# A change to a kernel

A Trainium2 kernel in raw Bass. Each change is traced through the code before it is run; then its result is given, and at the end why.

## The inputs

From the reference program:

~~~python
kernel_name = 'mk_recurrent_d2_jaxref_r8_3c6b36'
~~~

The reference program's inputs, by name, type and shape:

~~~text
L0_attn_x: float32 [4, 512, 256]
L0_attn_W_q: float32 [256, 256]
L0_attn_W_kv: float32 [256, 256]
L0_attn_W_o: float32 [256, 256]
L0_ffn_router_w: float32 [64, 256]
L0_ffn_w_gate: float32 [64, 256, 96]
L0_ffn_w_up: float32 [64, 256, 96]
L0_ffn_w_down: float32 [64, 96, 256]
L1_attn_norm_w: float32 [256]
L1_attn_wq: float32 [2048, 256]
L1_attn_wk: float32 [2048, 256]
L1_attn_wv: float32 [2048, 256]
L1_attn_wo: float32 [256, 2048]
L1_attn_qA: float32 [16, 256]
L1_attn_qB: float32 [2048, 16]
L1_attn_kA: float32 [16, 256]
L1_attn_kB: float32 [2048, 16]
L1_attn_vA: float32 [16, 256]
L1_attn_vB: float32 [2048, 16]
L1_attn_oA: float32 [16, 2048]
L1_attn_oB: float32 [256, 16]
L1_ffn_gate_w: float32 [16, 256]
L1_ffn_sgate_w: float32 [1, 256]
L1_ffn_w13: float32 [16, 352, 256]
L1_ffn_w2: float32 [16, 256, 176]
L1_ffn_shared_gate_up_w: float32 [1408, 256]
L1_ffn_shared_down_w: float32 [256, 704]
~~~

## The kernel

This version passes the check below. Parts that the changes do not touch are left out, as marked.

~~~python
from contextlib import ExitStack
import concourse.bass as bass
import numpy as np
from concourse import mybir
F32 = mybir.dt.float32
BF16 = mybir.dt.bfloat16
F16 = mybir.dt.float16
U32 = mybir.dt.uint32
I32 = mybir.dt.int32
ALU = mybir.AluOpType
ACT = mybir.ActivationFunctionType
AX = mybir.AxisListType
P = 128
T = 2048
NB, SEQ, D = 4, 512, 256
NT = T // P
# ... lines 17 to 30 left out
SCALE = DH ** -0.5
RMS_EPS = 1e-6
E1, K1, F1, FS = 16, 4, 176, 704
FC = -(-FS // P)
XT = T * K1 // P + E1
XSLOTS = XT * P
KW = P + WIN
# ... lines 38 to 40 left out
def constants():
# ... lines 42 to 46 left out
    c["iota"] = np.tile(s[None, :], (P, 1))
    c["pid"] = s[:, None]
# ... lines 49 to 64 left out
    q, k = s[:, None], np.arange(KW)[None, :] - WIN
    seen = (k <= q) & (k >= q - WIN + 1)
    c["mask_first"] = np.where(seen & (k >= 0), 0.0, -1e30)
    c["mask"] = np.where(seen, 0.0, -1e30)
    return {name: np.ascontiguousarray(a, dtype=np.float32) for name, a in c.items()}
def build(nc, io, dbg):
    ctx = ExitStack()
    with ctx:
        def sb(name, shape, dt=F32):
            return ctx.enter_context(nc.sbuf_tensor(name, shape, dt))
        def sem(name):
            return ctx.enter_context(nc.semaphore(name))
# ... lines 77 to 80 left out
        long_d = dram("long_d", (2, 4 * RANK, H1 * DH), F16)
        short_d = dram("short_d", (2, 4 * RANK, D), F16)
        wqk_d = dram("wqk_d", (NG, P, 2 * DC * 512))
        xn2_d = dram("xn2_d", (T, D))
        z1_d = dram("z1_d", (NT * K1 * P, D))
# ... lines 86 to 91 left out
        iota = sb("iota", [P, P])
        iota_bf = sb("iota_bf", [P, P], BF16)
        pid = sb("pid", [P, 1])
# ... lines 95 to 108 left out
        wvo16 = wvo[:, 0:2 * UNITS * 512].bitcast(F16).rearrange("p (u a n) -> p u a n", u=2 * UNITS, a=2)
# ... lines 110 to 115 left out
        w4 = sb("w4", [P, NT, K1])
        gate1 = sb("gate1", [P, NT])
        idx1 = sb("idx1", [P, XT], U32)
        put1 = sb("put1", [P, XT], U32)
        etab = sb("etab", [1, XT], I32)
        ARENA = 133 * 256
        arena = sb("arena", [P, ARENA])
        def flat(a):
            return a.rearrange("p a b -> p (a b)")
# ... lines 125 to 127 left out
            def take(self, parts, *shape, dt=F32):
                n = int(np.prod(shape))
                words = n if dt in (F32, U32, I32) else (n + 1) // 2
                a = arena[0:parts, self.at:self.at + words]
                self.at += words
                assert self.at <= ARENA, self.at
                if dt is not F32:
                    a = a.bitcast(dt)
                if len(shape) == 5:
                    a = a.rearrange("p (a b c d e) -> p a b c d e", a=shape[0], b=shape[1], c=shape[2], d=shape[3])
                if len(shape) == 2:
                    a = a.rearrange("p (a b) -> p a b", a=shape[0])
                if len(shape) == 3:
                    a = a.rearrange("p (a b c) -> p a b c", a=shape[0], b=shape[1])
                if len(shape) == 4:
                    a = a.rearrange("p (a b c d) -> p a b c d", a=shape[0], b=shape[1], c=shape[2])
                return a
        ps = [ctx.enter_context(nc.psum_tensor(f"ps{k}", [P, 512], F32)) for k in range(8)]
        turn = sem("turn")
        stage = sem("stage")
# ... lines 148 to 158 left out
        AHEAD = 4
        HC1 = NT * K1 // 2
        LORA_ORDER = (2, 0, 1)
        def upto(eng, s, k):
            eng.wait_ge(s, k + 1 + AHEAD)
        names = {}
        def loop_sem(name, by, per=1, cr=CR):
            s = sem(name)
# ... lines 167 to 176 left out
        consts_in, w0_in, w1_in, w0_mm = (sem(n) for n in ("consts_in", "w0_in", "w1_in", "w0_mm"))
        lora_mm, lora_add, hi_done, lo_done, wqk_out = (sem(n) for n in ("lora_mm", "lora_add", "hi_done", "lo_done", "wqk_out"))
        factors_kept, factors_in = sem("factors_kept"), sem("factors_in")
        x_in = sem("x_in")
        var_ready, std_ready, stats_ready = sem("var_ready"), sem("std_ready"), sem("stats_ready")
# ... lines 182 to 190 left out
        nrm_sq = sem("nrm_sq")
        chosen0, counted0, exp0_in, exp0_done, ohhi0_ready, table0_in, table0_mm = (
            sem(n) for n in ("chosen0", "counted0", "exp0_in", "exp0_done", "ohhi0_ready", "table0_in", "table0_mm"))
        qkn_ready = loop_sem("qkn_ready", "pool", 1, AHEAD)
        cum_ps = loop_sem("cum_ps", "pe", 1, AHEAD)
        cum_rd = loop_sem("cum_rd", "act", 1, AHEAD)
        y_ready = loop_sem("y_ready", "pool", 1, AHEAD)
        yT_ps = loop_sem("yT_ps", "pe", 1, AHEAD)
        yT_rd = loop_sem("yT_rd", "act", 1, AHEAD)
        s0_ps = loop_sem("s0_ps", "pe", 1, AHEAD)
        s0_rd = loop_sem("s0_rd", "act", 1, AHEAD)
        gathered = [sem(f"gathered{u}") for u in range(XGBUF)]
        we_in = [sem(f"we_in{u}") for u in range(WBUF)]
        xgT_ps = loop_sem("xgT_ps", "pe", 1, AHEAD)
        xgT_rd = loop_sem("xgT_rd", "act", 1, AHEAD)
        gu_ps = loop_sem("gu_ps", "pe", 1, AHEAD)
        sg_ready = loop_sem("sg_ready", "act", 1, AHEAD)
        hm_ready = loop_sem("hm_ready", "dve", 1, AHEAD)
        hmT_ps = loop_sem("hmT_ps", "pe", 1, AHEAD)
        hmT_rd = loop_sem("hmT_rd", "act", 1, AHEAD)
        y0_ps = loop_sem("y0_ps", "pe", 1, AHEAD)
        y0_rd = loop_sem("y0_rd", "dve", 1, AHEAD)
        y0_out = [sem(f"y0_out{u}") for u in range(4)]
        z_clear = sem("z_clear")
        share_ready, share_kept = sem("share_ready"), sem("share_kept")
        yg_in = [sem(f"yg_in{u}") for u in range(2)]
        mix_done, g_ready, x1_done, xn2_ready = sem("mix_done"), sem("g_ready"), sem("x1_done"), sem("xn2_ready")
# ... lines 218 to 225 stand in the diff
        swap_rd = loop_sem("swap_rd", "act", 1, AHEAD)
        cos_rd = loop_sem("cos_rd", "dve", 1, AHEAD)
        sin_done = loop_sem("sin_done", "pool", 1, AHEAD)
        rope_done = loop_sem("rope_done", "dve", 1, AHEAD)
        v_ps = loop_sem("v_ps", "pe", 1, AHEAD)
        v_rd = loop_sem("v_rd", "act", 1, AHEAD)
        sc_ps = loop_sem("sc_ps", "pe", 1, AHEAD)
        sm_done = loop_sem("sm_done", "dve", 1, AHEAD)
        pe_done = loop_sem("pe_done", "act", 1, AHEAD)
        pn_done = loop_sem("pn_done", "pool", 1, AHEAD)
        rs_done = loop_sem("rs_done", "dve", 1, AHEAD)
        pt_ps = loop_sem("pt_ps", "pe", 1, AHEAD)
        pt_rd = [loop_sem("pt_rd0", "act", 1, AHEAD), loop_sem("pt_rd1", "dve", 1, AHEAD)]
        ot_ps = loop_sem("ot_ps", "pe", 1, AHEAD)
        ot_rd = loop_sem("ot_rd", "dve", 1, AHEAD)
        ot_hi, picked = sem("ot_hi"), sem("picked")
        op_ps = loop_sem("op_ps", "pe", 1, AHEAD)
        op_rd = loop_sem("op_rd", "dve", 1, AHEAD)
        w13_in, w2_in = sem("w13_in"), sem("w2_in")
        xsT_ps = loop_sem("xsT_ps", "pe", 1, AHEAD)
        xsT_rd = loop_sem("xsT_rd", "act", 1, AHEAD)
        xs_lo = loop_sem("xs_lo", "dve", 1, AHEAD)
        gu1_ps = loop_sem("gu1_ps", "pe", 1, AHEAD)
# ... lines 249 to 254 left out
        ffn_in = sem("ffn_in")
        xb_in = [sem(f"xb_in{u}") for u in range(2)]
# ... lines 257 to 262 left out
        yr_in = [sem(f"yr_in{u}") for u in range(4)]
        sum_done, yr_used, g1_ready, fin_ready = (sem(n) for n in ("sum_done", "yr_used", "g1_ready", "fin_ready"))
        out_done = sem("out_done")
# ... lines 266 to 300 left out
        R1.at = at_ohe
        tab_rhs = R1.take(P, NC0, 2 * PAIRS, dt=BF16)
        R1.at = at_prod
        ohlo = R1.take(P, NC0, P, dt=BF16)
        R1.at = at_prod
        assert R1.at <= at_ohhi
        R1.at = at_ohhi
        mk0 = R1.take(P, NT, E0, dt=BF16)
        R1.at = at_prod
        ohs = [R1.take(P, NT, K0 // 2, E0, dt=BF16), R1.take(P, NT, K0 // 4, E0, dt=BF16)]
        R1.at = at_s2
# ... lines 312 to 315 left out
        R1.at = at_ohe
# ... lines 317 to 322 left out
        R1.at = at_prod
        NF = 4 * RANK * (H1 * DH + D) // P
        factors = R1.take(P, NF)
        factors16 = R1.take(P, 2, NF, dt=F16)
        assert R1.at <= at_ohhi
        R1.at = 127 * 256
# ... lines 329 to 331 left out
        wqk16 = R3.take(P, 2 * UNITS, 2, 512, dt=F16)
        R3.at = 0
        wqk_parts = R3.take(P, NG, 2 * DC * 512)
        R3.at = 512
        wqk_raw = R3.take(P, NG, 2, DC, 512)
        assert R3.at == 512 + 2 * UNITS * 512
        long16 = R3.take(3 * RANK, 4, H1 * DH, dt=F16)
        short16 = R3.take(3 * RANK, 4, D, dt=F16)
# ... lines 340 to 347 left out
        R6 = Region()
# ... lines 349 to 353 left out
        sm = R6.take(P, TPB, KW)
# ... lines 355 to 358 left out
        pT = R6.take(P, 2, 2 * KW)
        oT = [R6.take(P, 2, GH, SEQ, dt=F16) for _ in range(2)]
# ... lines 361 to 367 left out
        at_yg = R6.at
        yg = R6.take(P, 2, K0, D)
        th = R6.take(P, 2, D)
        R6_tail = R6_gap + 7860
        assert R6.at <= R6_tail
        R6.at = at_yg
        exA = R6.take(P, NT, E1)
        zA = R6.take(P, NT)
        sgA = R6.take(P, NT)
        idA = R6.take(P, NT, K1)
        ohA = R6.take(P, NT, K1, E1, dt=BF16)
        mkA = R6.take(P, NT, E1, dt=BF16)
        at_cnt = R6.at
        CHUNK = 8
        NCHUNK = NT * K1 // CHUNK
        ohhi1 = R6.take(P, CHUNK, XT, dt=F16)
        R6.at = at_cnt
        cnt = [R6.take(P, NT, E1) for _ in range(3)]
        rank = R6.take(P, NT, E1)
        ntl_i = R6.take(P, E1, dt=I32)
        ntl = [R6.take(P, E1) for _ in range(3)]
        dstA = R6.take(P, NT * K1)
        dstI = R6.take(P, NT * K1, dt=I32)
        loI = R6.take(P, NT * K1, dt=I32)
# ... lines 392 to 398 stand in the diff
        prodA = R6.take(P, NT, K1, E1)
        R6.at = at_prodA
# ... lines 401 to 407 stand in the diff
        idxI, idxhi, idxlo = (R6.take(P, XT, dt=I32) for _ in range(3))
        empty = R6.take(P, XT)
        R6.at = at_end
        assert R6.at <= R6_tail
        R6.at = R6_tail
        cos = R6.take(P, SEQ)
        sin = R6.take(P, SEQ)
        mask0 = R6.take(P, KW)
        mask1 = R6.take(P, KW)
        at_group = R6.at
        wqk_f = [R6.take(P, 2 * DC * 512) for _ in range(2)]
        hx_f = [R6.take(P, TPB, 2, 2, P) for _ in range(2)]
        R6.at = at_group
        wqk = [R6.take(P, 2 * DC, 2, 512, dt=F16) for _ in range(2)]
        hx = [R6.take(P, TPB, 2, 2 * D, dt=F16) for _ in range(2)]
        yg_of = [yg[:, 0], yg[:, 1], flat(hx_f[1].rearrange("p a b c d -> p (a b c) d")).rearrange("p (k d) -> p k d", k=K0),
                 wqk_f[1].rearrange("p (k d) -> p k d", k=K0)]
        R7 = Region()
        GU = DC * 2 * F1
        w13 = R7.take(P, E1, 2, GU, dt=F16)
        R7.at = 2 * GU
        w13_raw = R7.take(P, E1, DC, 2 * F1)
        w2a = R7.take(P, E1, D)
        R7.at = max(R7.at, R6_gap)
        SGU = 2 * DC
        at_sgw = R7.at
        sgw16 = R7.take(P, SGU, 2, FS, dt=F16)
        R7.at = at_sgw + FS
# ... lines 436 to 439 left out
        R7.at = at_xb
        xb16 = R7.take(P, 2, TPB, 2, DC * P, dt=F16)
# ... lines 442 to 449 left out
        yr = wv_flat.rearrange("p (u k d) -> p u k d", u=4, k=K1)
        xsT = wo_flat[:, 0:4 * D].bitcast(F16).rearrange("p (u a n) -> p u a n", u=4, a=2)
# ... lines 452 to 458 left out
        def seen(eng, s, k, per=1):
            if k >= 0:
                eng.wait_ge(s, (k + 1) * per)
# ... lines 462 to 470 left out
        FOLLOW_AT = {TPB * b + q: SUM_AT[TPB * b + TPB - 1] + 3 + q for b in range(1, NB) for q in range(TPB)}
        T0 = FOLLOW_AT[NT - 1] + 1
        CHUNK0 = T0 + 11
# ... lines 474 to 507 left out
        def _(sp):
# ... lines 509 to 514 left out
            for t, name in ((ident, "ident"), (tri, "tri"), (iota, "iota"), (pid, "pid"), (tile_id, "tile_id"), (norm_w, "norm_w")):
# ... lines 516 to 544 left out
            for n in range(4):
                sp.dma_start(z_d[n * NT * K0 // 4 * P:(n + 1) * NT * K0 // 4 * P, :].rearrange("(a p b) d -> p a (b d)", p=P, b=2),
                             zeros.unsqueeze(1).to_broadcast([P, NT * K0 // 8, 512])).then_inc(z_clear, 16)
# ... lines 548 to 568 left out
            def load_rows(t):
                if t >= TPB:
                    seen(sp, mix_done, t - 2)
                landed = xb_in if 2 <= t < TPB else yg_in
                sp.dma_start(rows_of(t), z_d[t * K0 * P:(t + 1) * K0 * P, :].rearrange("(k p) d -> p k d", p=P)).then_inc(landed[t % 2], 16)
            def store_tile(t):
                b, q = t // TPB, t % TPB
                seen(sp, xn2_ready, t)
                sp.dma_start(xn2_d[t * P:(t + 1) * P, :], s_sb[:, t]).then_inc(kept[b], 16)
                seen(sp, tr5_rd, t)
                seen(sp, h_lo, t)
                sp.dma_start(xT_d[t], hx_f[b % 2][:, q, :, 1]).then_inc(kept[b], 16)
            def load_group(n):
                if n >= 2:
                    upto(sp, proj_mm, 2 * GH * (n - 1) - 1)
# ... lines 584 to 590 left out
            seen(sp, mix_done, TPB - 1)
# ... lines 592 to 598 left out
            for h in range(NH):
# ... lines 600 to 606 left out
                if h == T0 + 20:
                    sp.wait_ge(tables_done, 1)
# ... lines 609 to 625 left out
            for u in range(4):
                sp.wait_ge(y0_out[u], 16 * (PAIRS + XT) // 4)
            def load_choices(t):
                if t >= 4:
                    seen(sp, yr_used, t - 4)
                sp.dma_start(yr[:, t % 4], z1_d[t * K1 * P:(t + 1) * K1 * P, :].rearrange("(k p) d -> p k d", p=P)).then_inc(yr_in[t % 4], 16)
# ... lines 632 to 636 left out
            for b in range(1, NB + 1):
# ... lines 638 to 640 left out
                for t in range(stored, NT if b == NB else TPB * b - 1):
                    seen(sp, fin_ready, t)
# ... lines 643 to 646 left out
        def _(pe):
# ... lines 648 to 704 left out
            for half in range(2):
                counts = ps[6 + half]
                pe.matmul(counts[:, :], tri_bf[:, :], flat(mk0[:, half * HALF:(half + 1) * HALF]), start=True, stop=False,
                          skip_group_check=True)
                for n in range(half * HALF + HALF - 1):
                    to = max(n + 1 - half * HALF, 0)
                    last = pe.matmul(counts[:, to * E0:HALF * E0], ones_bf[:, :], mk0[:, n:n + 1].to_broadcast([P, HALF - to, E0]),
                                     start=False, stop=(n == half * HALF + HALF - 2), skip_group_check=True)
# ... lines 713 to 721 left out
            def keep_clock(bank, n):
                for _ in range(n):
                    pe.matmul(ps[bank][:, :], ones_bf[:, :], ones_bf[:, :].unsqueeze(1).to_broadcast([P, 4, P]), start=True, stop=True)
# ... lines 725 to 755 left out
            def low_rank(n):
                if n == 0:
                    pe.wait_ge(factors_in, 16 * 6)
                seen(pe, lora_add, n - 1)
# ... lines 760 to 791 left out
            stage_end(pe, 3)
            def turn_rows(t, bank):
                seen(pe, xn2_ready, t)
                for k, a in ((0, hh2[:, t % 2]), (1, s_sb[:, t])):
                    for c in range(DC):
                        last = pe.transpose(ps[bank][:, (2 * k + c) * P:(2 * k + c + 1) * P], a[:, c * P:(c + 1) * P], ident[:, :])
                last.then_inc(tr5_ps, 1)
            def router(t, out):
                seen(pe, tr5_rd, t)
                for c in range(DC):
                    last = pe.matmul(out, xnT5[:, t % 2, c], gtT[:, c, :], start=(c == 0), stop=(c == DC - 1), skip_group_check=True)
                return last
            for t in range(TPB + 1):
                if t < TPB:
                    seen(pe, h_lo, t - 2)
                    turn_rows(t, t % 2)
                if t:
                    last = router(t - 1, ps[3][:, (t - 1) * (E1 + 1):t * (E1 + 1)])
            last.then_inc(lg5_ps, 1)
            def project(h):
                gg, hh, bb = h // GH % 2, h % GH, h // H1 % 2
                if hh == 0:
                    pe.wait_ge(wqk_ld[gg], 16 * (h // GH // 2 + 1))
                if h % H1 == 0:
# ... lines 816 to 822 stand in the diff
                                             start=(c == 0 and w == x), stop=(c == DC - 1 and w == 1))
                    last.then_inc(proj_mm, 1)
            def values(n, q):
                g, bb = n % NG, n // NG % 2
                if q == 0:
                    upto(pe, op_rd, 2 * n - 4)
                upto(pe, v_rd, n * TPB + q - 1)
                if g == 0:
                    seen(pe, tr5_rd, n // NG * TPB + q)
                    seen(pe, h_lo, n // NG * TPB + q)
                for c in range(DC):
                    for x, w in PARTS:
                        last = pe.matmul(ps[2][:, :], hx[bb][:, q, x, c * P:(c + 1) * P], wvo16[:, UNITS + c * NG + g, w],
                                         start=(c == 0 and w == x), stop=(c == DC - 1 and x == 1))
                last.then_inc(v_ps, 1)
            def scores(h, u):
                upto(pe, sm_done, h - 1)
                for t in tiles_at(FOLLOW_AT, h - 2):
# ... lines 841 to 851 stand in the diff
                    last = pe.matmul(ps[3 + q // 2][:, (q % 2) * KW:(q % 2 + 1) * KW], qr[:, u, q * P:(q + 1) * P],
                                     kr[:, u, q * P:q * P + KW], start=True, stop=True, skip_group_check=True)
                last.then_inc(sc_ps, 1)
            def turn_probs(h):
                upto(pe, pn_done, h)
                for half in range(2):
                    upto(pe, pt_rd[half], h - 1)
                    for q in range(2):
                        tile, at = 2 * half + q, q * KW
                        last = pe.transpose(ps[5 + half][:, at + WIN:at + KW], pp[h % 2][:, tile, P:2 * P], ident[:, :])
                        if tile:
                            last = pe.transpose(ps[5 + half][:, at:at + WIN], pp[h % 2][0:WIN, tile, 0:P], ident[0:WIN, 0:WIN])
                    last.then_inc(pt_ps, 1)
            def attend(h):
                n, gg, hh = h // GH, h // GH % 2, h % GH
                upto(pe, ot_rd, h - 1)
                if hh == 0:
                    upto(pe, op_rd, 2 * n - 1)
                upto(pe, pt_rd[0], h)
                for k in range(TPB):
                    if k == 1:
                        upto(pe, pt_rd[1], h)
                    n = min(KW, SEQ - k * P)
                    last = pe.matmul(ps[7][:, k * P:k * P + n], vv[gg][:, k, hh * DH:(hh + 1) * DH], flat(pT)[:, WIN + k * KW:WIN + k * KW + n],
                                     start=(k == 0), stop=(k == TPB - 1), skip_group_check=True)
# ... lines 877 to 896 left out
            seen(pe, lg5_rd, 0)
            scores(0, 0)
            for h in range(NH):
# ... lines 900 to 904 left out
                if h + GH < NH:
                    for t in tiles_at(FOLLOW_AT, h - 1):
                        seen(pe, tr5_rd, t)
                        seen(pe, h_lo, t)
                    if h == T0 + 3:
                        pe.wait_ge(counted_rd, 1)
# ... lines 911 to 918 left out
                if h == T0 + 2:
                    pe.wait_ge(chosen, 1)
                    upto(pe, v_rd, h + GH)
                    upto(pe, op_rd, 2 * ((h + 1) // GH) - 2)
                    pe.matmul(ps[2][:, 0:NT * E1], tri_bf[:, :], flat(mkA), start=True, stop=True)
                    pe.matmul(ps[2][:, NT * E1:2 * NT * E1], ones_bf[:, :], flat(mkA), start=True, stop=True).then_inc(counted, 1)
# ... lines 925 to 935 left out
            def shared_down(b, k, after_routed):
                t = TPB * b + k
                upto(pe, hs_ready, FC * b + FC - 1)
                if b >= 2:
                    seen(pe, sum_done, t - TPB)
                else:
                    upto(pe, ys_rd, t - TPB)
                if after_routed:
                    upto(pe, y1_rd, XT - 1)
# ... lines 945 to 992 left out
            def routed(j):
                if j + 2 < XT:
# ... lines 995 to 998 left out
                if j + 3 < XT:
                    rows_in(j + 3, (j + 3) % 4)
                if j + 2 < XT:
# ... lines 1002 to 1011 left out
            for j in range(XT):
# ... lines 1013 to 1017 left out
        def _(act):
# ... lines 1019 to 1022 left out
            def normed(t, u):
                free(act, xnT_ps, t)
                xn_stored.free(act, t, u)
                nc.scalar.activation(xn[:, u], row(x_sb[:, bass.ds(t, 1), :]), ACT.Identity,
                                     bias=nmr[:, bass.ds(t, 1)], scale=rstd[:, bass.ds(t, 1)]).then_inc(xn_ready, 1)
            def turned(t, u):
                done(act, xnT_ps, t)
                free(act, qkv_ps, t)
                nc.scalar.activation(flat(xnT[:, u]), ps[u][:, 0:D], ACT.Copy).then_inc(xnT_rd, 1)
            def qkv_out(t, u):
                done(act, qkv_ps, t)
                nc.scalar.activation(row(qkv[:, bass.ds(t, 1), :]), ps[2 + u][:, :], ACT.Copy).then_inc(qkv_rd, 1)
# ... lines 1035 to 1051 left out
            nc.scalar.activation(flat(ss), flat(ss), ACT.Sqrt).then_inc(nrm_sq, 1)
            stage_end(act, 1)
            def sum_out(t, u):
                upto(act, cum_ps, t)
                upto(act, y_ready, t - 2)
                nc.scalar.activation(cs[:, u], ps[u][:, 0:D], ACT.Copy).then_inc(cum_rd, 1)
            def spectral(b, last_batch):
                for tt in range(TPB):
# ... lines 1060 to 1062 left out
                    nc.scalar.activation(flat(yT[:, u]), ps[2 + u][:, 0:D], ACT.Copy).then_inc(yT_rd, 1)
# ... lines 1064 to 1066 left out
                    nc.scalar.activation(row(s_sb[:, bass.ds(t, 1), :]), ps[4 + u][:, 0:D], ACT.Copy, scale=0.5).then_inc(s0_rd, 1)
# ... lines 1068 to 1071 left out
            nc.scalar.activation(flat(exA0), flat(exA0), ACT.Exp)
            nc.scalar.activation(flat(ex8), flat(ex8), ACT.Exp)
# ... lines 1074 to 1078 left out
            nc.scalar.activation(tab_rhs[:, :, 0:PAIRS], ohhi, ACT.Copy, scale=pid[:, 0:1]).then_inc(table0_in, 1)
            stage_end(act, 2)
            def high_part(n):
# ... lines 1082 to 1085 left out
                nc.scalar.activation(parts[:, 0], sums[:, n % 4], ACT.Copy, scale=unit_scale(n)).then_inc(hi_done, 1)
            def rows_out(j):
                upto(act, xgT_ps, j)
                upto(act, gu_ps, j - 4)
                nc.scalar.activation(flat(xgT[:, j % 4]), ps[j % 2][:, 0:D], ACT.Copy).then_inc(xgT_rd, 1)
# ... lines 1091 to 1094 left out
            def turned_out(j):
                upto(act, hmT_ps, j)
                upto(act, y0_ps, j - 4)
                nc.scalar.activation(hmT[:, j % 4], ps[6][0:F0, 0:P], ACT.Copy).then_inc(hmT_rd, 1)
# ... lines 1099 to 1115 left out
            def half_gate(t):
                seen(act, mix_done, t)
                nc.scalar.activation(th[:, t % 2], mix[:, t % 2], ACT.Tanh, scale=0.5).then_inc(g_ready, 1)
            def roots(k, at):
                seen(act, var_ready, k)
                nc.scalar.activation(st[:, 2:4, at], st[:, 2:4, at], ACT.Sqrt).then_inc(std_ready, 1)
            def normed2(t, k):
                seen(act, stats_ready, k)
                seen(act, tr5_ps, t - 2)
                nc.scalar.activation(s_sb[:, t], x_sb[:, t], ACT.Identity, bias=nmr[:, t:t + 1], scale=rstd[:, t:t + 1])
                act.drain()
                nc.scalar.activation(hh2[:, t % 2], s_sb[:, t], ACT.Copy, scale=rms[:, t:t + 1]).then_inc(xn2_ready, 1)
            def turned_rows(t, bank):
                b, q = t // TPB, t % TPB
                seen(act, tr5_ps, t)
                if b >= 2:
                    act.wait_ge(kept[b - 2], 16 * 2 * TPB)
                nc.scalar.activation(hx[b % 2][:, q, 0], ps[bank][:, 0:2 * D], ACT.Copy, scale=UP_X)
                nc.scalar.activation(flat(xnT5[:, t % 2]), ps[bank][:, D:2 * D], ACT.Copy)
                act.drain().then_inc(tr5_rd, 1)
            half_gate(0)
            half_gate(1)
            half_gate(2)
            roots(1, slice(0, 2))
            half_gate(3)
            normed2(0, 0)
            normed2(1, 0)
            turned_rows(0, 0)
            roots(2, slice(2, TPB))
            turned_rows(1, 1)
            normed2(2, 1)
            normed2(3, 1)
            turned_rows(2, 0)
            turned_rows(3, 1)
# ... lines 1150 to 1156 stand in the diff
            def probs_out(h):
                upto(act, pt_ps, 2 * h)
                upto(act, ot_ps, h - 1)
                nc.scalar.activation(pT[:, 0, WIN:2 * KW], ps[5][:, WIN:2 * KW], ACT.Copy).then_inc(pt_rd[0], 1)
            def value_out(n, q):
                upto(act, v_ps, n * TPB + q)
                nc.scalar.activation(vv[n % 2][:, q], ps[2][:, :], ACT.Copy, scale=DOWN).then_inc(v_rd, 1)
            def output_high(h):
                n, gg, hh = h // GH, h // GH % 2, h % GH
                if hh == 0:
                    upto(act, op_ps, 2 * n - 3)
                upto(act, ot_ps, h)
                nc.scalar.activation(oT[gg][:, 0, hh], ps[7][:, :], ACT.Copy, scale=UP_X).then_inc(ot_hi, 1)
            def exponentials(h, u):
                upto(act, sm_done, h)
                upto(act, pt_ps, 2 * h - 3)
                upto(act, rs_done, h - 1)
                for q in range(TPB):
                    nc.scalar.activation(pp[u][:, q, P - WIN:2 * P], sm[:, q], ACT.Exp, bias=mn[:, q:q + 1], scale=-1.0,
                                         accum_out=rs[:, q:q + 1])
                act.drain().then_inc(pe_done, 1)
            swap(0)
            for q in range(TPB):
                value_out(0, q)
            swap(1)
            exponentials(0, 0)
            def shared_high(n):
# ... lines 1184 to 1186 left out
                nc.scalar.activation(sgw16[:, n, 0], sgw[:, n], ACT.Copy, scale=UP_W).then_inc(hi_done, 1)
            for h in range(NH):
# ... lines 1189 to 1192 left out
                elif h == NH - 2:
                    shared_high(1)
                probs_out(h)
                if h == NH - 1:
                    shared_high(3)
                if h + 1 < NH:
                    exponentials(h + 1, (h + 1) % 2)
                if h == NH - 3:
                    shared_high(0)
                if h == NH - 2:
                    shared_high(2)
                if h + GH < NH:
                    value_out(h // GH + 1, h % GH)
                output_high(h)
                for t in tiles_at(SUM_AT, h):
                    half_gate(t)
                for t in tiles_at(SUM_AT, h - 1):
                    if t % TPB == TPB - 1:
                        roots(t // TPB + 2, slice(t - TPB + 1, t + 1))
                for t in tiles_at(FOLLOW_AT, h + 1):
                    normed2(t, t // TPB + 1)
                if h == T0 + 1:
                    act.wait_ge(exp5_in, 1)
                    nc.scalar.activation(flat(exA), flat(exA), ACT.Exp)
# ... lines 1217 to 1226 stand in the diff
            def shared_gate(b, c):
                n, rows = FC * b + c, min(P, FS - c * P)
                upto(act, gus_ps, n)
                upto(act, hs_ready, n - 2)
                nc.scalar.activation(sgs[0:rows, c % 2], ps[2 * (c % 2)][0:rows, :], ACT.Silu, scale=DOWN).then_inc(sgs_ready, 1)
            for c in range(FC):
                shared_gate(0, c)
                for e in SPLIT_AFTER[c]:
                    if e == 0:
                        act.wait_ge(ffn_in, 48 + 16 * DC)
                    if e == E1 // 2:
                        act.wait_ge(w13_in, 16 * DC)
                    if e >= 2:
                        act.wait_ge(lo_done, 4 * UNITS + SGU + e - 1)
                    nc.scalar.activation(w13[:, e, 0], flat(w13_raw[:, e]), ACT.Copy, scale=UP_W).then_inc(hi_done, 1)
            def rows_out(j, u):
                upto(act, xsT_ps, j)
                upto(act, gu1_ps, j - 4)
                nc.scalar.activation(xsT[:, u, 0], ps[0][:, 0:D], ACT.Copy, scale=UP_X).then_inc(xsT_rd, 1)
            def gate_out(s_in, s_free, s_out, j, u):
                upto(act, s_in, j)
                upto(act, s_free, j - 2)
                nc.scalar.activation(sg1[:, u % 2], ps[1 + u][:, 0:F1], ACT.Silu, scale=DOWN).then_inc(s_out, 1)
            def h_out(s_in, s_free, s_out, j, u):
                upto(act, s_in, j)
                upto(act, s_free, j - 2)
                nc.scalar.activation(h1T[:, u, 0:P], ps[5][:, 0:P], ACT.Copy)
                nc.scalar.activation(h1T[0:F1 - P, u, P:2 * P], ps[5][0:F1 - P, P:2 * P], ACT.Copy)
                act.drain().then_inc(s_out, 1)
            def routed(j):
                h_out(h1T_ps, y1_ps, h1T_rd, j, j % 2)
                if j + 3 < XT:
                    rows_out(j + 3, (j + 3) % 4)
                if j + 2 < XT:
# ... lines 1261 to 1265 left out
            for j in range(XT):
                routed(j)
            def out_gate(t):
                seen(act, sum_done, t)
                seen(act, fin_ready, t - 2)
# ... lines 1271 to 1279 left out
        def _(dve):
# ... lines 1281 to 1309 left out
            nc.vector.tensor_copy(iota_bf[:, :], iota[:, :])
# ... lines 1311 to 1329 left out
            nc.vector.reciprocal(flat(ss), flat(ss))
# ... lines 1331 to 1333 left out
            nc.vector.tensor_tensor(oh_flat, iota_bf[:, 0:E0].unsqueeze(1).to_broadcast([P, NC0, E0]),
                                    idA0.unsqueeze(2).to_broadcast([P, NC0, E0]), ALU.is_equal)
# ... lines 1336 to 1342 left out
            nc.vector.tensor_tensor(exA0, lgA0, mxA0[:, :, 0:1].to_broadcast([P, NT, E0]), ALU.subtract)
            nc.vector.tensor_tensor(ex8, mxA0, mxA0[:, :, 0:1].to_broadcast([P, NT, K0]), ALU.subtract)
            nc.vector.tensor_scalar(tileA0, iota[:, :], 1.0, None, ALU.add)
# ... lines 1346 to 1352 left out
            pos = flat(pos8[:, :, :])
            nc.vector.tensor_reduce(pos, prod.rearrange("p n k e -> p (n k) e"), AX.X, ALU.add)
            dve.drain()
            nc.vector.tensor_scalar(badA0, pos, float(CAP), float(FULL), ALU.is_ge, ALU.mult)
            nc.vector.scalar_tensor_tensor(dstA0, idA0, float(CAP), pos, ALU.mult, ALU.add)
# ... lines 1358 to 1363 left out
            nc.vector.tensor_tensor(ohhi, iota_bf[:, 0:PAIRS].unsqueeze(1).to_broadcast([P, NC0, PAIRS]),
                                    hiA0.unsqueeze(2).to_broadcast([P, NC0, PAIRS]), ALU.is_equal)
            dve.drain().then_inc(ohhi0_ready, 1)
            nc.vector.tensor_tensor(ohlo, iota_bf[:, :].unsqueeze(1).to_broadcast([P, NC0, P]),
                                    loA0.unsqueeze(2).to_broadcast([P, NC0, P]), ALU.is_equal)
            nc.vector.tensor_tensor(tab_rhs[:, :, PAIRS:2 * PAIRS], ohhi, tileA0.unsqueeze(2).to_broadcast([P, NC0, PAIRS]), ALU.mult)
# ... lines 1370 to 1375 left out
            nc.vector.tensor_tensor(ex8, ex8, rz[:, :].unsqueeze(2).to_broadcast([P, NT, K0]), ALU.mult)
# ... lines 1377 to 1385 left out
            nc.vector.tensor_tensor(exA0, exA0, rz[:, :].unsqueeze(2).to_broadcast([P, NT, E0]), ALU.mult).then_inc(share_ready, 1)
# ... lines 1387 to 1389 left out
            nc.vector.tensor_scalar(tabe, ps[6][:, PAIRS:2 * PAIRS], 0.0, float(2 * NT * K0 * P), ALU.is_equal, ALU.mult)
            dve.drain()
            nc.vector.tensor_scalar(tabt, tabi, 3, None, ALU.arith_shift_right)
            nc.vector.scalar_tensor_tensor(tabp, tabi, float(P), tabf, ALU.mult, ALU.add)
            dve.drain()
            nc.vector.scalar_tensor_tensor(idx0[:, :], tabt, float(P), tabf, ALU.mult, ALU.add)
# ... lines 1396 to 1449 left out
            def finish(t):
                u = t % 2
                seen(dve, g_ready, t)
# ... lines 1453 to 1468 left out
            def scales(k, at):
                seen(dve, std_ready, k)
# ... lines 1471 to 1473 left out
            def rows_low(t, bank):
                seen(dve, tr5_rd, t)
# ... lines 1476 to 1482 left out
            summed(1)
            finish(0)
            summed(2)
            finish(1)
            dve.wait_ge(wqk_out, 16 * NG)
            nc.vector.memset(kr[:, :, 0:WIN], 0.0)
            for u in range(2):
                nc.vector.memset(pp[u][:, :, 0:P - WIN], 0.0)
            spreads(slice(0, 2))
            summed(3)
            finish(2)
            scales(1, slice(0, 2))
            finish(3)
            spreads(slice(2, TPB))
            rows_low(0, 0)
            scales(2, slice(2, TPB))
            rows_low(1, 1)
            rows_low(2, 0)
            rows_low(3, 1)
            dve.wait_ge(lg5_ps, 1)
            nc.vector.tensor_copy(flat(lgA[:, 0:TPB]), ps[3][:, 0:TPB * (E1 + 1)]).then_inc(lg5_rd, 1)
            dve.drain()
            for t in range(TPB):
# ... lines 1506 to 1513 stand in the diff
                upto(dve, sc_ps, h - 2)
                dst = qr[:, u] if s == 0 else kr[:, u, WIN:WIN + SEQ]
                nc.vector.tensor_tensor(dst, qk_c[:, s], qk_s[:, s], ALU.add).then_inc(rope_done, 1)
            def masked(h):
                upto(dve, sc_ps, h)
                upto(dve, pe_done, h - 1)
                for t in tiles_at(FOLLOW_AT, h - 2):
                    nc.vector.tensor_copy(lgA[:, t], ps[4][:, 2 * KW:2 * KW + E1 + 1])
# ... lines 1522 to 1528 stand in the diff
                                                   scale=-SCALE, scalar=3e38, op0=ALU.add, op1=ALU.min,
                                                   accum_out=mn[:, q:q + 1])
                dve.drain().then_inc(sm_done, 1)
            def inverse(h):
                upto(dve, pe_done, h)
                upto(dve, pn_done, h - 1)
                nc.vector.reciprocal(ri, rs).then_inc(rs_done, 1)
            def probs_out(h):
                upto(dve, pt_ps, 2 * h + 1)
                upto(dve, ot_ps, h - 1)
                nc.vector.tensor_copy(pT[:, 1, 0:2 * KW], ps[6][:, 0:2 * KW]).then_inc(pt_rd[1], 1)
            for h in range(2):
                cosine(h, 0)
                cosine(h, 1)
                turned(h, h, 0)
                turned(h, h, 1)
            masked(0)
            inverse(0)
            def shared_low(n):
                dve.wait_ge(hi_done, 4 * UNITS + n + 1)
                nc.vector.scalar_tensor_tensor(sgw16[:, n, 1], sgw[:, n], UP_W, sgw16[:, n, 0], ALU.mult, ALU.subtract).then_inc(lo_done, 1)
            def running(a, b, step, n):
                for _ in range(2):
                    dve.drain()
                    nc.vector.tensor_tensor(b[:, step:n], a[:, step:n], a[:, 0:n - step], ALU.add)
                    nc.vector.tensor_copy(b[:, 0:step], a[:, 0:step])
                    a, b, step = b, a, 2 * step
            def counts_out():
                dve.wait_ge(counted, 1)
                nc.vector.tensor_copy(flat(rank), ps[2][:, 0:NT * E1])
                nc.vector.tensor_copy(flat(cnt[0]), ps[2][:, NT * E1:2 * NT * E1])
# ... lines 1560 to 1570 stand in the diff
                if k == 1:
                    nc.vector.tensor_tensor(exA, lgA[:, :, 0:E1], mx5[:, :, 0:1].to_broadcast([P, NT, E1]), ALU.subtract)
                    nc.vector.tensor_tensor(w4[:, :, :], mx5[:, :, 0:K1], mx5[:, :, 0:1].to_broadcast([P, NT, K1]), ALU.subtract)
                    dve.drain().then_inc(exp5_in, 1)
                    nc.vector.tensor_copy(idA, mi5[:, :, 0:K1])
                    dve.drain()
                    for n in range(0, NT, 4):
                        nc.vector.tensor_tensor(ohA[:, n:n + 4].rearrange("p n k e -> p (n k) e"),
                                                iota_bf[:, 0:E1].unsqueeze(1).to_broadcast([P, 4 * K1, E1]),
                                                flat(idA[:, n:n + 4]).unsqueeze(2).to_broadcast([P, 4 * K1, E1]), ALU.is_equal)
                if k == 2:
                    nc.vector.tensor_tensor(mkA, ohA[:, :, 0], ohA[:, :, 1], ALU.add)
                    nc.vector.tensor_tensor(rank, ohA[:, :, 2], ohA[:, :, 3], ALU.add)
                    dve.drain()
                    nc.vector.tensor_tensor(mkA, mkA, rank, ALU.add)
                    dve.drain().then_inc(chosen, 1)
                if k == 4:
                    nc.vector.tensor_copy(flat(cnt[2]), flat(cnt[0]))
                    running(cnt[2], cnt[1], 1, NT)
                if k == 5:
                    running(cnt[2], cnt[1], 4, NT)
                    dve.drain()
                    nc.vector.tensor_scalar(ntl_i, cnt[2][:, NT - 1], float(P - 1), None, ALU.add)
                    dve.drain()
                    nc.vector.tensor_scalar(ntl_i, ntl_i, 7, None, ALU.arith_shift_right)
                if k == 6:
                    nc.vector.tensor_tensor(rank, rank, cnt[2], ALU.add)
                    nc.vector.tensor_copy(ntl[0], ntl_i)
                    nc.vector.tensor_copy(ntl[2], ntl_i)
                    running(ntl[2], ntl[1], 1, E1)
                    running(ntl[2], ntl[1], 4, E1)
                    dve.drain()
                    nc.vector.tensor_tensor(ntl[0], ntl[2], ntl[0], ALU.subtract)
                    nc.vector.tensor_tensor(rank, rank, cnt[0], ALU.subtract)
                    dve.drain()
                    nc.vector.tensor_scalar(ntl[0], ntl[0], float(P), None, ALU.mult)
                if k == 7:
                    nc.vector.tensor_tensor(etmp, iota[0:1, 0:XT].unsqueeze(2).to_broadcast([1, XT, E1]),
                                            ntl[2][0:1].unsqueeze(1).to_broadcast([1, XT, E1]), ALU.is_ge)
                    nc.vector.tensor_tensor(rank, rank, ntl[0].unsqueeze(1).to_broadcast([P, NT, E1]), ALU.add)
                    dve.drain()
                    nc.vector.tensor_reduce(etf, etmp, AX.X, ALU.add)
                    dve.drain()
                    nc.vector.tensor_scalar(etab[:, :], etf, float(E1 - 1), None, ALU.min)
                if k == 8:
                    for j in range(K1):
                        nc.vector.tensor_tensor(prodA[:, :, j], ohA[:, :, j], rank, ALU.mult)
                if k == 9:
                    nc.vector.tensor_reduce(dstA, prodA.rearrange("p n k e -> p (n k) e"), AX.X, ALU.add)
                    dve.drain()
                    nc.vector.tensor_copy(dstI, dstA)
# ... lines 1622 to 1629 stand in the diff
                    chunk(k - 10)
                if k == 10 + NCHUNK:
                    nc.vector.tensor_scalar(idxI, idxf, -float(P), 0.0, ALU.add, ALU.max)
                    nc.vector.tensor_scalar(empty, idxf, 0.0, float(2 * NT * K1 * P), ALU.is_equal, ALU.mult)
                    dve.drain()
                    nc.vector.tensor_scalar(idxhi, idxI, 9, None, ALU.arith_shift_right)
                    nc.vector.tensor_scalar(idxlo, idxI, P - 1, None, ALU.bitwise_and)
                    nc.vector.scalar_tensor_tensor(put1[:, :], idxf, -float(P), empty, ALU.add, ALU.add)
                    dve.drain()
                    nc.vector.tensor_copy(empty, idxlo)
                    dve.wait_ge(exp5_done, 1)
                    nc.vector.tensor_reduce(zA, exA, AX.X, ALU.add)
                    nc.vector.tensor_scalar(sgA, sgA, 1.0, None, ALU.add)
                    dve.drain()
                    nc.vector.reciprocal(zA, zA)
                    nc.vector.reciprocal(gate1[:, :], sgA)
                    dve.drain()
                    nc.vector.tensor_tensor(w4[:, :, :], w4[:, :, :], zA.unsqueeze(2).to_broadcast([P, NT, K1]), ALU.mult)
                    nc.vector.scalar_tensor_tensor(idx1[:, :], idxhi, float(P), empty, ALU.mult, ALU.add)
                    dve.drain().then_inc(tables_done, 1)
            for h in range(NH):
                n, gg, hh = h // GH, h // GH % 2, h % GH
                ahead = h + 2 < NH
                if ahead:
# ... lines 1654 to 1658 left out
                if h == T0 + 3:
# ... lines 1660 to 1682 left out
                if hh < GH - 1:
                    tables(h - T0)
                seen(dve, ot_hi, h)
                nc.vector.scalar_tensor_tensor(oT[gg][:, 1, hh], ps[7][:, :], UP_X, oT[gg][:, 0, hh], ALU.mult, ALU.subtract)\
                    .then_inc(ot_rd, 1)
                if hh == GH - 1:
                    for t in tiles_at(SUM_AT, h):
                        summed(t)
                    tables(h - T0)
# ... lines 1692 to 1709 left out
            for c in range(FC):
                shared_product(0, c)
                for e in SPLIT_AFTER[c]:
                    dve.wait_ge(hi_done, 4 * UNITS + SGU + e + 1)
                    nc.vector.scalar_tensor_tensor(w13[:, e, 1], flat(w13_raw[:, e]), UP_W, w13[:, e, 0], ALU.mult, ALU.subtract)\
# ... lines 1715 to 1725 left out
            def routed(j):
                if j + 3 < XT:
                    rows_low(j + 3, (j + 3) % 4)
                if j + 2 < XT:
# ... lines 1730 to 1737 left out
            for j in range(XT):
                routed(j)
            def routed_sum(t):
# ... lines 1741 to 1743 left out
                for j in range(1, K1):
# ... lines 1745 to 1753 left out
            def result(t):
                u = t % 2
                seen(dve, g1_ready, t)
# ... lines 1757 to 1773 left out
        def _(pool):
# ... lines 1775 to 1786 left out
            def normalise(t, u):
                a = row(qkv[:, bass.ds(t, 1), :]).rearrange("p (h k) -> p h k", k=HD0)
                nc.gpsimd.tensor_tensor(a, a, row(ss[:, bass.ds(t, 1), :]).unsqueeze(2).to_broadcast([P, 2 * H0, HD0]), ALU.mult)\
# ... lines 1790 to 1835 left out
            def sine(h):
                for s in range(2):
                    upto(pool, swap_rd, 2 * h + s)
                    nc.gpsimd.tensor_tensor(qk_s[:, s], qk_s[:, s], sin, ALU.mult).then_inc(sin_done, 1)
            def normalized(h, u):
                upto(pool, rs_done, h)
                a = pp[u][:, :, P - WIN:2 * P]
                nc.gpsimd.tensor_tensor(a, a, ri.unsqueeze(2).to_broadcast([P, TPB, KW]), ALU.mult).then_inc(pn_done, 1)
# ... lines 1844 to 1855 left out
            def scatter_tile(j):
                upto(pool, y1_rd, j)
                pool.indirect_dma_start(z1_d, bass.IndirectOffsetOnAxis(ap=put1[:, j:j + 1], axis=0), y1s[:, j % 4], None,
                                        bounds_check=NT * K1 * P - 1, oob_is_err=False).then_inc(y0_out[j % 4], 16)
            for j in range(4):
                gather_tile(j)
            for j in range(XT):
                if j + 4 < XT:
# ... lines 1864 to 1866 left out
            for j in range(XT - 3, XT):
# ... lines 1868 to 1896 left out
~~~

## The check

Each version is built for the chip and then run in the instruction-level simulator with its race detector on. The run must end, and the outputs must be finite and agree with the reference within bounds. A version can fail by a data race, a semaphore race, a deadlock, NaN or inf, wrong values, a read of memory that it has not written, or a refusal by the build. The simulator fills memory that was never written with NaN and refuses most reads of bytes that still belong to an earlier tile.

## Change 1, to the kernel above

~~~diff
--- before.py
+++ after.py
@@ -218,8 +218,8 @@
         tr5_ps, tr5_rd, h_lo = sem("tr5_ps"), sem("tr5_rd"), sem("h_lo")
         lg5_ps, lg5_rd = sem("lg5_ps"), sem("lg5_rd")
         kept = [sem(f"kept{b}") for b in range(NB)]
-        chosen, counted, counted_rd, exp5_in, exp5_done, chunk_in, tables_done = (
-            sem(n) for n in ("chosen", "counted", "counted_rd", "exp5_in", "exp5_done", "chunk_in", "tables_done"))
+        chosen, counted, counted_rd, exp5_in, exp5_done, tables_done = (
+            sem(n) for n in ("chosen", "counted", "counted_rd", "exp5_in", "exp5_done", "tables_done"))
         tabs_in = sem("tabs_in")
         wqk_ld = [sem(f"wqk_ld{u}") for u in range(2)]
         proj_mm = loop_sem("proj_mm", "pe", 1, AHEAD)
@@ -392,7 +392,8 @@
         hiI = R6.take(P, NT * K1, dt=I32)
         loA = R6.take(P, NT * K1)
         hiA = R6.take(P, NT * K1)
-        colA = R6.take(P, NT * K1)
+        colA = R6.take(P, CHUNK)
+        later = R6.take(P, XT)
         etf = R6.take(1, XT)
         idxf = R6.take(P, XT)
         at_prodA = R6.at
@@ -401,7 +402,6 @@
         etmp = R6.take(1, XT, E1)
         R6.at = at_prodA
         ohlo1 = R6.take(P, 2, CHUNK, P, dt=F16)
-        ohtok = R6.take(P, 2, CHUNK, XT, dt=F16)
         ohcol = R6.take(P, 2, CHUNK, XT, dt=F16)
         at_end = R6.at
         R6.at = at_prodA
@@ -816,7 +816,7 @@
                     seen(pe, tr5_rd, h // H1 * TPB + TPB - 1)
                     seen(pe, h_lo, h // H1 * TPB + TPB - 1)
                 for s in range(2):
-                    upto(pe, swap_rd, 2 * h + s - 2)
+                    upto(pe, cos_rd, 2 * h + s - 2)
                     for c in range(DC):
                         for w, x in PARTS:
                             last = pe.matmul(ps[s][:, :], wqk[gg][:, s * DC + c, w, hh * DH:(hh + 1) * DH], hx[bb][:, :, x, c * P:(c + 1) * P],
@@ -841,11 +841,9 @@
                     router(t, ps[4][:, 2 * KW:2 * KW + E1 + 1])
                 if 0 <= h - 1 - CHUNK0 < NCHUNK:
                     c = h - 1 - CHUNK0
-                    seen(pe, chunk_in, c)
+                    seen(pe, picked, c)
                     for i in range(CHUNK):
-                        pe.matmul(ps[4][:, 2 * KW:2 * KW + XT], ohlo1[:, c % 2, i], ohtok[:, c % 2, i], start=(i == 0), stop=False,
-                                  skip_group_check=True)
-                        pe.matmul(ps[4][:, 2 * KW:2 * KW + XT], ohlo1[:, c % 2, i], ohcol[:, c % 2, i], start=False, stop=(i == CHUNK - 1),
+                        pe.matmul(ps[4][:, 2 * KW:2 * KW + XT], ohlo1[:, c % 2, i], ohcol[:, c % 2, i], start=(i == 0), stop=(i == CHUNK - 1),
                                   skip_group_check=True)
                 upto(pe, rope_done, 2 * h + 1)
                 for q in range(TPB):
@@ -1150,7 +1148,7 @@
             def swap(h):
                 for s in range(2):
                     k = 2 * h + s
-                    upto(act, cos_rd, k)
+                    upto(act, proj_mm, k)
                     upto(act, rope_done, k - 2)
                     nc.scalar.activation(qk_s[0:64, s], ps[s][64:P, :], ACT.Copy)
                     nc.scalar.activation(qk_s[64:P, s], ps[s][0:64, :], ACT.Copy).then_inc(swap_rd, 1)
@@ -1217,10 +1215,6 @@
                     nc.scalar.activation(flat(w4[:, :, :]), flat(w4[:, :, :]), ACT.Exp)
                     nc.scalar.activation(sgA, lgA[:, :, E1], ACT.Exp, scale=-1.0)
                     act.drain().then_inc(exp5_done, 1)
-                if 0 <= h - T0 - 10 < NCHUNK:
-                    c = h - T0 - 10
-                    act.wait_ge(picked, c + 1)
-                    nc.scalar.activation(flat(ohtok[:, c % 2]), flat(ohhi1), ACT.Copy, scale=pid[:, 0:1]).then_inc(chunk_in, 1)
             stage_end(act, 4)
             def evacuate(dst, src):
                 nc.scalar.activation(dst, src, ACT.Copy)
@@ -1506,8 +1500,7 @@
                 best(t)
             dve.wait_ge(tabs_in, 64)
             def cosine(h, s):
-                upto(dve, proj_mm, 2 * h + s)
-                upto(dve, rope_done, 2 * h + s - 2)
+                upto(dve, swap_rd, 2 * h + s)
                 nc.vector.tensor_tensor(qk_c[:, s], ps[s][:, :], cos, ALU.mult).then_inc(cos_rd, 1)
             def turned(h, u, s):
                 upto(dve, sin_done, 2 * h + s)
@@ -1522,7 +1515,11 @@
                 if h - 1 == CHUNK0:
                     nc.vector.tensor_copy(idxf, ps[4][:, 2 * KW:2 * KW + XT])
                 if 0 < h - 1 - CHUNK0 < NCHUNK:
+                    c = h - 1 - CHUNK0
+                    nc.vector.tensor_scalar(later, ps[4][:, 2 * KW:2 * KW + XT], 0.0, float(CHUNK * P * c), ALU.is_gt, ALU.mult)
                     nc.vector.tensor_tensor(idxf, idxf, ps[4][:, 2 * KW:2 * KW + XT], ALU.add)
+                    dve.drain()
+                    nc.vector.tensor_tensor(idxf, idxf, later, ALU.add)
                 for q in range(TPB):
                     mask = mask0 if q == 0 else mask1
                     nc.vector.tensor_tensor_reduce(out=sm[:, q], in0=ps[3 + q // 2][:, (q % 2) * KW:(q % 2 + 1) * KW], in1=mask,
@@ -1560,11 +1557,10 @@
                 dve.drain().then_inc(counted_rd, 1)
             def chunk(c):
                 at = slice(CHUNK * c, CHUNK * (c + 1))
-                seen(dve, chunk_in, c - 1)
                 nc.vector.tensor_tensor(ohhi1, iota_bf[:, 0:XT].unsqueeze(1).to_broadcast([P, CHUNK, XT]),
                                         hiA[:, at].unsqueeze(2).to_broadcast([P, CHUNK, XT]), ALU.is_equal)
                 dve.drain()
-                nc.vector.tensor_tensor(ohcol[:, c % 2], ohhi1, colA[:, at].unsqueeze(2).to_broadcast([P, CHUNK, XT]), ALU.mult)
+                nc.vector.tensor_tensor(ohcol[:, c % 2], ohhi1, colA.unsqueeze(2).to_broadcast([P, CHUNK, XT]), ALU.mult)
                 nc.vector.tensor_tensor(ohlo1[:, c % 2], iota_bf[:, :].unsqueeze(1).to_broadcast([P, CHUNK, P]),
                                         loA[:, at].unsqueeze(2).to_broadcast([P, CHUNK, P]), ALU.is_equal).then_inc(picked, 1)
             def tables(k):
@@ -1622,8 +1618,9 @@
                     dve.drain()
                     nc.vector.tensor_scalar(loI, dstI, P - 1, None, ALU.bitwise_and)
                     nc.vector.tensor_scalar(hiI, dstI, 7, None, ALU.arith_shift_right)
-                    nc.vector.tensor_scalar(colA, iota[:, 0:NT * K1], 1.0, float(P), ALU.add, ALU.mult)
+                    nc.vector.tensor_scalar(colA, iota[:, 0:CHUNK], 1.0, float(P), ALU.add, ALU.mult)
                     dve.drain()
+                    nc.vector.tensor_scalar(colA, colA, pid[:, 0:1], None, ALU.add)
                     nc.vector.tensor_copy(loA, loI)
                     nc.vector.tensor_copy(hiA, hiI)
                 if 10 <= k < 10 + NCHUNK:
~~~

### Trace

1. Hunks in order.
 - `chunk_in` leaves the semaphore list.
 - `colA` shrinks from `NT * K1` to `CHUNK` words, and `later`, `[P, XT]` F32, is new in R6.
 - `ohtok` is no longer taken, so `at_end` moves.
 - `project` waits on `cos_rd` instead of `swap_rd` before reusing `ps[0]`/`ps[1]`.
 - `scores` waits on `picked`, not `chunk_in`, and runs one matmul per `i` instead of two into `ps[4][:, 2 * KW:2 * KW + XT]`.
 - `swap` waits on `proj_mm`.
 - ACT's per-chunk block with `chunk_in` is removed.
 - `cosine` waits only on `swap_rd`.
 - `masked` computes `later` and adds it to `idxf`.
 - `chunk` loses its wait, and its `ohcol` uses the whole of `colA`.
 - `colA` becomes (iota + 1) * 128 + pid over 8 columns.

2. Space. XT = 2048*4/128 + 16 = 80. Before `at_prodA` the change is -56 + 80 = +24 words. Above it, `ohlo1` is 2*8*128/2 = 1024 words and `ohcol` 640, so the end moves from 2304 to 1664 words past `at_prodA`, a net fall of 616. The overlays still fit under `at_end`: `prodA` 1024, `etmp` 1280, and `idxI`, `idxhi`, `idxlo`, `empty` 320. `CHUNK = 8` is assigned above `colA`, so the name exists.

3. Do the numbers agree? The old value for column n and partition p was (n+1)*128 + p. Now chunk c gives (i+1)*128 + p, and n = 8c + i leaves 1024*c missing.
 - The added line is `later = (ps > 0) * float(CHUNK * P * c)`, with CHUNK*P = 1024.
 - For c=0 the copy branch runs and no offset is due.
 - For c=3, i=2, p=5: 384+5 = 389, plus 3072, is 3461; the old form gives 27*128+5 = 3461.
 - For c=7, i=7, p=127: 1151+7168 = 8319; the old form gives 64*128+127 = 8319.
 - A real entry is at least 128, so `is_gt` 0 separates it from an empty slot, which sums exact zeros. Each slot receives one choice in all, so no offset is added twice.

4. Precision. `ohcol` is F16 and its largest value is 1151, below 2048, where F16 integers are exact. `ohlo1` is 0 or 1 and PSUM sums in fp32. `idxf` and `later` are F32. No rounding appears.

5. Is `colA` ready? The first `tensor_scalar` writes it, the existing `dve.drain()` follows, then the in-place add with `pid[:, 0:1]` runs. It is read in `chunk(0)` at k=10, one head later, behind `chunk`'s own drain. `pid` is loaded in the same SP loop as `iota`, which DVE already uses; the DVE wait itself is in left-out lines. A `[P, 1]` fp32 scalar is legal on VectorE. `colA` is two-dimensional, so `colA.unsqueeze(2).to_broadcast([P, CHUNK, XT])` has the right shape.

6. Is `later` safe? It is written from PSUM, then the `idxf` add runs, then `dve.drain()`, then the add of `later`. Both read-after-write pairs sit across that drain; the Trainium skill's VectorE page warns that the pipeline flush alone would not cover them. One PSUM operand per instruction is kept. `masked` has already waited `sc_ps` for h, and PE's next write of `ps[4]` in `scores(h+1)` waits `sm_done` for h, which follows these reads. No PE access overlaps.

7. Does `picked` cover both operands of the matmul? `chunk` writes `ohcol` and then `ohlo1`, the latter with `.then_inc(picked, 1)`. VectorE is strict FIFO, so `ohcol` is finished when the count moves. `seen(pe, picked, c)` asks for c+1, met only by chunk c. For c=0, chunk runs at head T0+10 and the reader is `scores(T0+12)`; for c=7, T0+17 and T0+19.

8. Slot reuse: may `chunk(c+2)` overwrite a slot PE still reads? `chunk(2)` runs at the end of DVE's head T0+12. PE read slot 0 in `scores(T0+12)`, whose `sc_ps` `masked(T0+12)` has waited on. ACT's `exponentials(h + 1, ...)` inside loop h needs `sm_done` for h+1, so `masked(h+1)` belongs to DVE's loop h and the margin is wider still. `ohhi1` is now read only by DVE, and the `dve.drain()` that ends `masked` stands between that read and the next head's rewrite, so the removed `chunk_in` wait has nothing left to protect.

9. At k=18 `idxI` and its neighbours overlay words 0 to 319 of `ohlo1` slot 0, last read by chunk 6. Chunk 7 is collected in `masked(T0+19)`, in loop T0+18 before the tail `tables`. `idxf` is complete there.

10. The reversed chain on `ps[0]`/`ps[1]`: PE raises `proj_mm`, ACT `swap` reads, `swap_rd`, DVE `cosine` reads, `cos_rd`, PE writes again. ACT and DVE reads of one bank would be a `PSUM_COLLISION`, but `upto(dve, swap_rd, 2 * h + s)` keeps them apart, the increment being on the second of two in-order ACT copies. PE's `upto(pe, cos_rd, 2 * h + s - 2)` implies both readers are done. For h=0 the count is met by the initial AHEAD; for h=1, s=0, it asks for item 0.

11. `cosine` dropped `rope_done`. The reader of `qk_c` is DVE's own add in `turned`, issued earlier, and `swap_rd` for k already implies `rope_done` k-2 through `swap`. `qk_s` keeps that wait on ACT, and Pool's `sine` still follows `swap_rd`.

12. Is there a cycle? Start: ACT runs `swap(0)` needing only `project(0)`; DVE does `cosine(0,*)`, then `turned(0)` after `sine`; PE's `project(1)` needs cos of head 0; ACT's `value_out` needs `values`, which needs no later DVE work; `swap(1)` needs `rope_done` of head 0. It advances.

13. Middle trip: DVE's `cosine(h+2)` now waits for ACT to finish loop h-1. ACT there waits on `ot_ps` h-1, `sm_done` h, `mix_done` and `exp5_in`, all produced by DVE or PE work within loop h-1. `swap` in ACT's loop precedes `probs_out`, since the printed `elif h == NH - 2` follows it. The calls of `scales` inside the DVE loop are left out; the schedule of `roots` at S+1 and `normed2` from S+2 leaves room for them. On the last heads `h + 2 < NH` stops both sides together.

14. Banks borrowed elsewhere: the loop's row turns are left out, but the printed waits on `tr5_rd`, `h_lo` and `counted_rd` stand before `values`, pointing to `ps[2]` rather than the swapped banks.

15. Weighing: the arithmetic, slots and semaphores all close. The riskiest new access is DVE's read of `ps[s]` right after ACT's, closed by `upto(dve, swap_rd, 2 * h + s)`. What remains is a possible cycle through left-out calls. The forecast is a pass.

Verdict before the run: it passes the check (chance of passing: 87 in 100).

### Result

The version failed with a data race.

~~~text
RaceCondition: Single-core race (core 0)
READ(arena) without proper synchronization with prior op WRITE(arena) which is DVE instruction #424, but this READ is only synchronized with DVE instructions through #422.
Prior Instruction I-15673 : DVE TensorTensor wait:S[swap_rd]>=5 out=[dt.float32@arena_set:[[34048, 128], [1, 512]]] in=[dt.float32@ps0_set:[[512, 128], [1, 512]], dt.float32@arena_set+23872:[[34048, 128], [1, 512]]] op=AluOpType.mult  update:S[cos_rd]++1
Current Instruction I-15678 : DVE TensorTensor wait:S[sc_ps]>=3 out=[dt.float32@arena_set+2048:[[34048, 128], [1, 512]]] in=[dt.float32@arena_set:[[34048, 128], [1, 512]], dt.float32@arena_set+1024:[[34048, 128], [1, 512]]] op=AluOpType.add  update:S[rope_done]++1
~~~

## Trying a fix

The write is DVE #424, `cosine(0, 0)`: `swap_rd>=5` is item 0 plus AHEAD, and it fills `qk_c` at arena 0. The read is the add in `turned` for h=0, s=0 (`sc_ps>=3`), which takes arena 0 and 1024 and writes 2048. DVE is known complete only through #422. Before the change, `cosine` raised `cos_rd`, ACT `swap` waited on it, then `swap_rd`, `sine` and `sin_done` carried that completion back to `turned`. The change made `swap` wait on `proj_mm` and `cosine` wait on `swap_rd`, so `sin_done` no longer implies `cosine`; issue order alone does not cover a read after a write. The add needs completion of its own engine's product. A `dve.drain()` directly before it serves every call and both s, while restoring the old `swap` wait would undo the reversed order and close a cycle.

~~~diff
--- before.py
+++ after.py
@@ -1507,4 +1507,5 @@
                 upto(dve, sc_ps, h - 2)
                 dst = qr[:, u] if s == 0 else kr[:, u, WIN:WIN + SEQ]
+                dve.drain()
                 nc.vector.tensor_tensor(dst, qk_c[:, s], qk_s[:, s], ALU.add).then_inc(rope_done, 1)
             def masked(h):
~~~

The drain completes `cosine` before the add reads `qk_c`; `sin_done` still covers `qk_s`. It adds no semaphore count or space, and earlier DVE instructions wait on nothing issued after it, so no new cycle. Rewriting `qk_c` stays behind `rope_done` through `swap` and `swap_rd`. The new `colA` and `later` reads already have drains. The remaining risk is a second fault hidden behind this early one, likely in left-out calls or the DVE wait for `pid`. Chance of passing: 88 in 100.

The patched version passed the check.

The pass confirms that the missing order before the add in `turned` was the only fault the check met, and that the left-out calls and the DVE wait for `pid`, a guess in the forecast, hid no other that the check finds; the patched version was not run on a chip. The drain cures the fault. It also waits for every earlier DVE instruction, the first add included when s=1. The reversed chain and the removal of `ohtok` stay. No other printed place shows the slip.

## Why change 1 failed

The rule: a VectorE read of bytes that an earlier VectorE instruction wrote needs a completion wait or a drain. The Trainium skill's VectorE page says that the flush after each op does not make such a read safe and that a semaphore does. Before the change, `swap`'s wait on `cos_rd` carried that order to `turned` through `sin_done`.

For a chip the harm is unclear: the page's measurements found stale reads between consecutive DVE ops and none once one op intervened, and in the printed prologue `cosine(0, 1)` lies between. That is an observation, not a guarantee.

The trace in hindsight. Step 11 stopped too early at "The reader of `qk_c` is DVE's own add in `turned`, issued earlier", which is true of the previous item's add. It examined only the overwrite of the old `qk_c` by the next `cosine`, which `swap`'s `rope_done` k-2 does cover. It never asked what orders the new write before the add that reads it. Step 6 had applied the right rule to `later` and its drain, yet step 11 did not apply it to `qk_c`. Step 15's "the arithmetic, slots and semaphores all close" is false for the same reason, and a cycle was not the only thing that remained.

The printed code showed it: `turned` waits only `sin_done` and `sc_ps`, `sine` waits `swap_rd`, and `swap` no longer waits `cos_rd`. Step 10 even wrote out the reversed chain, but followed it only for the PSUM banks. The recounted sums and chunk numbers of steps 2, 3, 8 and 9 hold, and the pass of the patched version agrees with them.

To carry over. When a change reverses the order of two engines' reads, list every consumer that was ordered by transitivity through the old chain, including a same-engine VectorE read of a value written a few instructions earlier, and find the wait or drain that now covers it.
